# A change to a kernel

A Trainium2 kernel in raw Bass. Each change is traced through the code before it is run; then its result is given, and at the end why.

## The inputs

The reference program's inputs, by name, type and shape:

~~~text
L0_attn_x: float32 [4, 2048, 256]
L0_attn_Wq: float32 [256, 256]
L0_attn_Wk: float32 [256, 256]
L0_attn_Wv: float32 [256, 256]
L0_attn_Wo: float32 [256, 256]
L0_attn_bo: float32 [256]
L0_ffn_w1: float32 [8, 256, 128]
L0_ffn_b1: float32 [8, 128]
L0_ffn_w2: float32 [8, 128, 256]
L0_ffn_b2: float32 [8, 256]
L0_ffn_centroids: float32 [8, 256]
L0_ffn_w_route: float32 [8, 256]
~~~

## The kernel

This version passes the check below. Parts that the changes do not touch are left out, as marked.

~~~python
import math
from collections import namedtuple
from contextlib import ExitStack
import concourse.bass as bass
from concourse import mybir
F32 = mybir.dt.float32
BF16 = mybir.dt.bfloat16
F32R = mybir.dt.float32r
I32 = mybir.dt.int32
ALU = mybir.AluOpType
ACT = mybir.ActivationFunctionType
AX = mybir.AxisListType
P = 128
B, N, D = 4, 2048, 256
H, HD = 16, 16
E, F = 8, 128
CH = 512
NC = N // CH
NCH = B * NC
TT = CH // P
KD = D // P
JH = 4
NG = H // JH
NKB = N // P
R = 3
# ... lines 26 to 28 left out
SIDES = 2
PAIRS = JH // SIDES
ROWS = P // SIDES
# ... lines 32 to 34 left out
AHEAD = 5
GROUPS = B * NG
KEPT = 83968
Engines = namedtuple("Engines", "sync tensor scalar gpsimd vector")
Opening = namedtuple("Opening", "prepare_pe prepare_act prepare_pool prepare_dve route_turned route_read att_highs att_lows x_and_bias "
                                "projected with_input statistics roots norm turned spread routed scores_read scored_back gate scored exped first_product")
def done(n):
    return n + 1 + LEAD
def two_before(n):
    return n - 1 + LEAD
def wait_alone(eng, semaphore, value, passed):
    eng.wait_ge(semaphore, value)
    eng.sem_inc(passed, 1)
def where(eng, flag, value):
    return eng.If(eng.value_load(flag[0:1, 0:1], min_val=0, max_val=1) == value)
def layer_kernel(nc, x, wqkv, wo, bo, w1, b1, w2, b2, lowest, cent, wr, cos, sin, tri, causal, head_mask, ident, out):
    ctx = ExitStack()
    with ctx:
        def sb(name, shape, dt=F32):
            return ctx.enter_context(nc.sbuf_tensor(name, shape, dt))
# ... lines 55 to 61 stand in the diff
        last = nc.sbuf_usable_end // 32 * 32
        sb("kept", [P, (KEPT + 64) // 4])
        kept = Area(nc, first, first + KEPT)
        ident_sb = kept("ident_sb", [P, P])
        load_const(nc, ctx, sb, sem, ident, ident_sb)
        bounded = kept("bounded", [1, 1], I32)
        projection = kept.offset
        weights = ExpertWeights(kept, sem)
        weights.inputs(kept)
        chunks = ChunkInputs(Area(nc, weights.inputs_at, first + KEPT), [sem(f"c_att_loaded{u}") for u in range(2)], x,
                             att_dram)
        attend(nc, ctx, Area(nc, projection, first + KEPT), Area(nc, first + KEPT + 64, last), x, wqkv, cos, sin,
               head_mask, tri, causal, ident_sb, bank, bounded, parts_dram, v_dram, att_dram, chunks,
               Area(nc, chunks.end, first + KEPT), weights, (wo, bo, w1, b1, w2, b2, lowest, cent, wr), out)
class Area:
    def __init__(self, nc, offset, end):
        self.nc, self.offset, self.end = nc, offset, end
    def __call__(self, name, shape, dt=F32):
        t = self.nc.alloc_sbuf_tensor_at(name, shape, dt, offset=self.offset)
        self.offset += (4 * math.prod(shape[1:]) + 31) // 32 * 32
        assert self.offset <= self.end, (name, self.offset, self.end)
        return t
def load_const(nc, ctx, sb, sem, ident, ident_sb):
    loaded = sem("ident_loaded")
    with nc.Block() as block:
        @block.sync
        def _(sp):
            sp.dma_start(ident_sb[:], ident).then_inc(loaded, 16)
            sp.wait_ge(loaded, 16)
class Heads:
# ... lines 92 to 99 stand in the diff
        self.x_sb = [sb(f"c_x_sb{u}", [P, TT, D]) for u in range(2)]
        self.loaded, self.x, self.att_dram, self.end = loaded, x, att_dram, sb.offset
    def load(self, sp, n, u):
        sp.dma_start(self.att_sb[u][:], self.att_dram[bass.ds(n, 1)].rearrange("o (k p) t -> p (o k) t", p=P))\
          .then_inc(self.loaded[u], 16)
        sp.dma_start(self.x_sb[u][:], self.x[bass.ds(n * CH, CH), :].rearrange("(t p) d -> p t d", p=P))\
          .then_inc(self.loaded[u], 16)
LOADS = 2 * SIDES * R + 1
def qk_loads(heads, parts_dram, b, g, t=(slice(0, N), slice(0, N))):
    for to, picked, q in ((heads.q, QPART, 0), (heads.k, KPART, 1)):
        for side in range(SIDES):
            for r, part in enumerate(picked):
                row = side * ROWS + r * HD
                by_head = parts_dram[part, q, bass.ds(b, 1)].rearrange("o (d g j s) t -> s d (o g) j t", g=NG, j=PAIRS, s=SIDES)
                if t[q] is not None:
                    yield (to[row:row + HD, :, t[q]].bitcast(F32),
                           by_head[side, :, bass.ds(g, 1), :, t[q]].rearrange("d o j t -> d (o j) t"))
def load_heads(sp, heads, parts_dram, v_dram, b, g, loaded, queries=slice(0, NC), keys=slice(0, NC)):
    tokens = [None if chunks is None else slice(chunks.start * CH, chunks.stop * CH) for chunks in (queries, keys)]
# ... lines 119 to 127 stand in the diff
        self.bo_sb = sb("c_bo", [P, TT, D])
        self.w1_sb = [sb(f"c_w1{i}", [P, KD, E, F], F32R) for i in range(2)]
        self.b1_sb = sb("c_b1", [P, E])
        self.w2_sb = [sb(f"c_w2{i}", [P, E, D], F32R) for i in range(2)]
        self.b2_in = sb("c_b2_in", [3 * E, D])
        self.lowest_sb = sb("c_lowest", [3 * E, 1])
        self.b2_high = sb("c_b2_high", [3 * E, D], F32R)
        self.b2_sb = sb("c_b2", [3 * E, D], F32R)
        self.cent_sb = sb("c_cent", [E, D])
        self.cent_sq = sb("c_cent_sq", [E, D])
        self.cent_n = sb("c_cent_n", [E, 1])
        self.cent_s = sb("c_cent_s", [E, 1])
        self.cent_half = sb("c_cent_half", [E, 1])
        self.wr_sb = sb("c_wr", [E, D])
        self.loaded = sem("c_weights_loaded")
# ... lines 143 to 153 left out
    def load(self, sp, wo, bo, w1, b1, w2, b2, lowest, cent, wr):
# ... lines 155 to 161 left out
        for to, source in transfers:
            sp.dma_start(to, source).then_inc(self.loaded, 16)
        self.count = len(transfers)
    def highs(self, nc, dve):
# ... lines 166 to 169 left out
        dve.wait_ge(self.loaded, 16 * self.count)
# ... lines 171 to 192 left out
class Part:
    def __init__(self, c, kb, at, off, width):
        self.c, self.kb = c, kb
        self.columns, self.queries = slice(at, at + width), slice(off, off + width)
        self.tokens = slice(c * CH + off, c * CH + off + width)
        self.keys = slice(kb * P, (kb + 1) * P)
class Step:
    def __init__(self, g, *parts):
        self.g, self.parts = g, parts
        self.masked = [p.columns.start // P for p in parts if p.kb >= p.c * TT]
def step_order():
    order = []
    def full(c):
        return [Step(g, Part(c, kb, 0, 0, CH)) for kb in range(c * TT)]
# ... lines 207 to 212 left out
    def alternate(diagonal, blocks):
        for i, block in enumerate(blocks):
# ... lines 215 to 232 left out
UNITS = 8
# ... lines 234 to 238 left out
LATER = NCH - AHEAD
# ... lines 240 to 257 left out
def attend(nc, ctx, kept, area, x, wqkv, cos, sin, head_mask, tri, causal, ident_sb, bank, bounded, parts_dram, v_dram,
# ... lines 259 to 264 left out
    sums = area("b_sums", [P, CH // (2 * HD)])
# ... lines 266 to 277 left out
    f_mv = area("f_mv", [P, TT, 2])
    f_var = area("f_var", [P, TT])
    f_rstd = area("f_rstd", [P, TT])
    minus_half = area("f_minus_half", [P, TT])
    qkv_loaded = [sem(f"b_qkv_loaded{u}") for u in range(2)]
    over_first = Area(nc, area.offset, area.end)
    over_both = Area(nc, area.offset, area.end)
    groups = [Heads(area, qkv_loaded[0], 0)]
    over_first.end = area.offset
    over_probs, over_heads = Area(nc, area.offset, area.end), None
    PB = 8
    probs = [area(f"b_probs{i}", [P, 2, CH]) for i in range(PB)]
    over_probs.end = area.offset
    top = Area(nc, area.end - 4 * (2 * PAIRS * N + NKB * JH * 2 * HD), area.end)
    assert area.offset <= top.offset
# ... lines 293 to 299 stand in the diff
    over_both.end = over_probs.end
    opens, experts_run, experts_out_stored = experts(nc, ctx, chunks, weights, ident_sb, bank, out,
                             {"between": between, "kept": behind_chunks, "first": over_first,
                              "probs": Area(nc, over_probs.offset, over_probs.end),
                              "second": Area(nc, over_heads.offset, over_heads.end)})
    unbounded_run = attend_unbounded(nc, ctx, causal, ident_sb, bank, parts_dram, v_dram, att_dram, groups[1], chunks,
                                     over_both)
    homes = (kept, over_probs)
    x_sb = [homes[u](f"a_x{u}", [P, TT, D]) for u in range(2)]
    xn = [homes[u](f"a_xn{u}", [P, TT, D]) for u in range(2)]
    xnT = [[homes[u](f"a_xnT{u}{i}", [P, KD, CH], F32R) for i in range(2)] for u in range(2)]
    over_w_in = Area(nc, over_probs.offset, over_probs.end)
    w_in = over_probs("a_w_in", [P, KD, 3 * D])
    gram = over_probs("a_gram", [P, NT, KD * P])
    head_sb = over_probs("a_head_mask", [P, D])
    homes = (kept, over_heads)
    cosed = [homes[q](f"a_cosed{q}", [P, KD, CH]) for q in range(2)]
    sined = [homes[q](f"a_sined{q}", [P, KD, CH]) for q in range(2)]
# ... lines 318 to 324 stand in the diff
    gram_step = sem("a_gram_step")
    limits_turned = sem("a_limits_turned")
    weights_loaded = sem("a_weights_loaded")
    angles_loaded = [sem(f"a_angles_loaded{c}") for c in range(NC)]
    x_loaded = [sem(f"a_x_loaded{u}") for u in range(2)]
    consts_set = sem("a_consts_set")
    ln_step = sem("a_ln_step")
    var_ready = sem("a_var_ready")
    std_ready = sem("a_std_ready")
    factors_ready = sem("a_factors_ready")
    shift_ready = sem("a_shift_ready")
    xn_ready = sem("a_xn_ready")
    xnT_summed = sem("a_xnT_summed")
    xnT_high_ready = sem("a_xnT_high_ready")
    xnT_ready = sem("a_xnT_ready")
# ... lines 340 to 350 left out
    v_stored = [sem(f"a_v_stored{u}") for u in range(2)]
# ... lines 352 to 358 left out
    unit_read = sem("f_unit_read")
# ... lines 360 to 378 left out
    for n, step in enumerate(steps):
        for part in step.parts:
            first_of.setdefault((step.g, part.c), n)
            last_of[step.g, part.c] = n
    finished = sorted(last_of, key=last_of.get)
    finished_at = {last_of[chunk]: z for z, chunk in enumerate(finished)}
    group_end = [max(last_of[g, c] for c in range(NC)) for g in range(GROUPS)]
# ... lines 386 to 390 left out
    for n, step in enumerate(steps):
        for part in step.parts:
            chunk = step.g, part.c
# ... lines 394 to 401 left out
        return bank[:, 2 * (r % 3):2 * (r % 3) + 2, :]
    def scores_slot(m):
        return slot(ring_at[True, m])
    def unit_slot(j):
        return slot(ring_at[False, j])
    def batch_and_chunk(n):
        return n // NC, n % NC
    def all_out(sp, at):
        for stored in experts_out_stored:
            sp.wait_ge(stored, 16 * ((at + NCH) // 2 + 1))
    with nc.Block() as block:
        @block.sync
        def _(sp):
            def load_x(n, to, loaded):
# ... lines 416 to 423 stand in the diff
                    sp.dma_start(parts_dram[i, q, b, :, c * CH:(c + 1) * CH].rearrange("(k p) t -> p k t", p=P),
                                 pair[:, i].bitcast(F32)).then_inc(stored, 16)
            def load_angles(c):
                for to, source in ((cos_sb, cos), (sin_sb, sin)):
                    sp.dma_start(to[:, c * CH:(c + 1) * CH], source[:, c * CH:(c + 1) * CH]).then_inc(angles_loaded[c], 16)
            load_x(0, x_sb[0], x_loaded[0])
            sp.dma_start(w_in[:], wqkv.rearrange("(k p) n -> p k n", p=P)).then_inc(weights_loaded, 16)
            load_x(1, x_sb[1], x_loaded[1])
            load_angles(0)
            sp.dma_start(head_sb[:], head_mask).then_inc(head_loaded, 16)
            load_angles(1)
            sp.wait_ge(xn_ready, 1 + LEAD)
            load_x(2, x_sb[0], x_loaded[0])
            load_angles(2)
            load_angles(3)
            sp.dma_start(tri_sb[:], tri).then_inc(tri_loaded, 16)
            def all_stored(n):
                for u in range(2):
                    count = (n - u + 2) // 2
                    sp.wait_ge(parts_stored[u], 16 * STORES * (count + 1))
                    sp.wait_ge(v_stored[u], 16 * (count + 1))
            for n in range(AHEAD):
                u = n % 2
                for later in ((n + 3, n + 4) if n == 0 else (n + 4,)):
                    if later < AHEAD:
                        sp.wait_ge(xn_ready, done(later - 2))
                        load_x(later, x_sb[later % 2], x_loaded[later % 2])
                if n + 3 == AHEAD:
                    sp.wait_ge(xn_ready, done(AHEAD - 1))
                    load_x(AHEAD, x_sb[0], f_x_loaded)
                if n == 4:
                    all_stored(3)
                    load_heads(sp, groups[0], parts_dram, v_dram, 0, 0, groups[0].loaded, slice(3, 4), slice(2, 4))
                sp.wait_ge(v_ready, done(n))
                store_v(n, v_sb[u], v_stored[u])
# ... lines 459 to 461 left out
                if n == 2:
                    all_stored(1)
                    load_heads(sp, groups[0], parts_dram, v_dram, 0, 0, first_loaded, slice(0, 2), slice(0, 2))
                if n == 3:
                    all_stored(2)
                    load_heads(sp, groups[0], parts_dram, v_dram, 0, 0, second_loaded, slice(2, 3), None)
            def load_later(i):
                sp.wait_ge(f_xn_ready, i)
                load_x(AHEAD + i, x_sb[0], f_x_loaded)
            load_later(1)
            all_stored(AHEAD - 1)
            load_heads(sp, groups[1], parts_dram, v_dram, 0, 1, groups[1].loaded)
            def store_chunk(z):
                g, c = finished[z]
                sp.wait_ge(o_ready, z + 1)
                for j in range(JH):
                    row = (g % NG * JH + j) * HD
                    sp.dma_start(att_dram[g // NG * NC + c, row:row + HD, :],
                                 o_norm[z % 2][j * 2 * HD:j * 2 * HD + HD, :]).then_inc(o_stored[z % 2], 16)
            def load_group(g):
                sp.wait_ge(steps_summed, group_end[g - 2] + 1)
                if g % NG == 0:
                    projected = g + NC - AHEAD
# ... lines 485 to 487 left out
                load_heads(sp, groups[g % 2], parts_dram, v_dram, g // NG, g % NG, groups[g % 2].loaded)
            for n in range(len(steps)):
                g, at = place(n)
                if at == 4 and g == GROUPS - 2:
                    sp.wait_ge(weights.low_ready, 1)
                    for k in range(2):
                        sp.wait_ge(o_stored[k], 16 * JH * (NC * NG // 2))
                    for n in range(2):
                        chunks.load(sp, n, n)
                if at == 5 and g >= 1:
                    store_chunk(NC * g - 1)
# ... lines 499 to 505 left out
                if at == 13:
                    store_chunk(NC * g)
                if at == 18 and g < LATER:
                    sp.wait_ge(f_part_low, 2 * g + 1)
                    store_parts(AHEAD + g, 0, parts[0][0], f_parts_stored[0])
                if at == 22:
                    store_chunk(NC * g + 1)
                if at == 28:
                    store_chunk(NC * g + 2)
                if at == 29 and g + 2 < LATER:
                    load_later(g + 2)
                if at == 31 and g < LATER:
                    sp.wait_ge(unit_read, (g + 1) * UNITS)
                    store_v(AHEAD + g, v_sb[0], f_v_stored)
                if at == 33 and g < LATER:
                    sp.wait_ge(f_part_low, 2 * g + 2)
                    store_parts(AHEAD + g, 1, parts[0][1], f_parts_stored[1])
            store_chunk(len(finished) - 1)
            for k in range(2):
                sp.wait_ge(o_stored[k], 16 * JH * len(finished) // 2)
# ... lines 526 to 534 left out
        def _(pe):
# ... lines 536 to 564 left out
            for n in range(AHEAD):
                u = n % 2
                pe.wait_ge(xnT_ready, done(n))
                for t in range(NT):
# ... lines 569 to 575 left out
                    if t == KD - 1 and n + 1 < AHEAD:
# ... lines 577 to 583 left out
            def slot_free(r):
                if r >= 3:
# ... lines 586 to 588 left out
                    else:
                        pe.wait_ge(unit_read, j + 1)
                elif r >= 1:
                    pe.wait_ge((rot_ready[0], k_read)[r - 1], AHEAD + 1)
            def scores(m):
                n, pair = m // 2, m % PAIRS
                g, parts = steps[n].g, steps[n].parts
                c, kb = parts[0].c, parts[0].kb
                if g == 0 and pair == 0:
# ... lines 598 to 601 left out
                    if c == 2 and kb == c * TT:
# ... lines 603 to 606 left out
                for part in parts:
                    for side in range(SIDES):
                        of = slice(side * ROWS, side * ROWS + R * HD)
                        mm = pe.matmul(scores_slot(m)[:, side, part.columns], k_sb[g % 2][of, pair, part.keys],
                                       q_sb[g % 2][of, pair, part.tokens], start=True, stop=True)
                mm.then_inc(scores_summed, 1)
            def outputs(n):
                g, parts = steps[n].g, steps[n].parts
                if steps[n].masked:
                    pe.wait_ge(probs_masked, masks_by[n + 1])
                else:
                    pe.wait_ge(probs_ready, 2 * n + 2)
                for i, part in enumerate(parts):
                    chunk = g, part.c
                    if first_of[chunk] == n:
                        if freed_by[chunk]:
                            pe.wait_ge(o_copied, freed_by[chunk])
                        else:
                            pe.wait_ge(v_ready, done(AHEAD - 1))
                            if half[chunk] == 1:
                                pe.wait_ge(gram_step, 5)
# ... lines 628 to 634 stand in the diff
                if kind == ROUTE:
                    opens.route_turned(pe, to[:, 0, :])
                elif kind in (P0A, P0B):
                    opens.projected(pe, 0, 0, kind - P0A, to[:, 0, :])
                elif kind == T0:
                    opens.turned(pe, 0, 0, to)
                elif kind == ROUTED0:
                    opens.routed(pe, 0, 0, to[:, 0, :])
                elif kind == BACK0:
                    opens.scored_back(pe, 0, to[:, 0, :])
                elif kind in (P1A, P1B):
                    opens.projected(pe, 1, 1, kind - P1A, to[:, 0, :])
                else:
                    opens.turned(pe, 1, 1, to)
            def unit(j):
                i, kind = j // UNITS, j % UNITS
# ... lines 651 to 655 left out
                if kind < Q:
                    pe.wait_ge(f_xn_ready, i + 1)
                    for t in range(TT):
                        mm = pe.transpose(to[:, 0, t * P:(t + 1) * P], xn[0][:, t, kind * P:(kind + 1) * P], ident_sb[:])
                elif kind < V:
                    pe.wait_ge(unit_read, i * UNITS + Q)
                    mm = qk_column(to[:, 0, :], kind - Q, 0)
                else:
                    for t in range(2):
                        mm = v_rows(to[:, 0, t * D:(t + 1) * D], 2 * (kind - V) + t, 0)
# ... lines 666 to 670 left out
            pe.wait_ge(v_ready, done(AHEAD - 1))
# ... lines 672 to 698 left out
        def _(act):
# ... lines 700 to 707 left out
            def normed(n, u):
                act.wait_ge(factors_ready, n + 1)
                act.wait_ge(xn_ready, done(n) - 1)
                for t in range(TT):
                    ins = nc.scalar.activation(shift[:, t], mv[:, t, 0:1], ACT.Copy, scale=rstd[:, 1, t:t + 1])
                ins.then_inc(shift_ready, 1)
                act.wait_ge(shift_ready, n + 1)
                act.wait_ge(xnT_summed, two_before(n))
                for t in range(TT):
                    ins = nc.scalar.activation(xn[u][:, t], x_sb[u][:, t], ACT.Identity, bias=shift[:, t],
                                               scale=rstd[:, 0, t:t + 1])
                ins.then_inc(xn_ready, 1)
            def turned(n, u):
                act.wait_ge(xnT_summed, done(n))
                nc.scalar.copy(xnT[u][0][:], bank[:, 0:KD, :]).then_inc(xnT_high_ready, 1)
            def high(n, u, q):
                act.wait_ge(rot_ready[q], n + 2)
                nc.scalar.copy(parts[u][q][:, 0], rot[u][q][:]).then_inc(part_high, 1)
            def q_high(n, u):
                act.wait_ge(parts_stored[u], 16 * STORES * (n // 2 + 1))
                high(n, u, 0)
            act.wait_ge(consts_set, 4)
            spread(0)
            normed(0, 0)
            spread(1)
            turned(0, 0)
            normed(1, 1)
            spread(2)
            turned(1, 1)
            q_high(0, 0)
            for n in range(AHEAD):
                u = n % 2
                if n + 2 < AHEAD:
                    normed(n + 2, u)
# ... lines 742 to 749 stand in the diff
                    spread(n + 3)
                if n + 2 < AHEAD:
                    turned(n + 2, u)
                if n + 1 < AHEAD:
                    q_high(n + 1, 1 - u)
            act.wait_ge(part_low, done(AHEAD - 2) * 2)
            for m in range(2 * len(steps)):
                act.wait_ge(scores_summed, m + 1)
                if m >= PB:
                    act.wait_ge(steps_summed, (m - PB) // 2 + 1)
                nc.scalar.activation(probs[m % PB][:], scores_slot(m), ACT.Exp, scale=1.0 / HD).then_inc(probs_ready, 1)
                if m % 2 == 1 and place(m // 2) == (GROUPS - 1, 16):
                    opens.exped(act, 0)
                    opens.prepare_act(act)
            act.wait_ge(steps_summed, len(steps))
            experts_run.scalar(act, 0)
            act.wait_ge(gram_step, 8)
            with where(act, bounded, 0):
                unbounded_run.scalar(act)
                experts_run.scalar(act, NCH)
        @block.gpsimd
        def _(pool):
            nc.gpsimd.memset(eps[:], 1e-5).then_inc(consts_set, 1)
            nc.gpsimd.memset(minus_half[:], -0.5).then_inc(consts_set, 1)
# ... lines 774 to 780 stand in the diff
                pool.wait_ge(part_high, n * 2 + q + 1)
                nc.gpsimd.tensor_tensor(parts[u][q][:, 1], rot[u][q][:], parts[u][q][:, 0].bitcast(F32),
                                        ALU.subtract).then_inc(part_low, 1)
            def k_rotated(n, u):
                pool.wait_ge(k_read, n + 2)
                nc.gpsimd.tensor_tensor(rot[u][1][:, 0], cosed[1][:, 0], sined[1][:, 1], ALU.subtract)
                nc.gpsimd.tensor_tensor(rot[u][1][:, 1], cosed[1][:, 1], sined[1][:, 0], ALU.add).then_inc(rot_ready[1], 1)
            pool.wait_ge(weights_loaded, 16)
            nc.gpsimd.tensor_copy(w[0][:], w_in[:]).then_inc(w_high_ready, 1)
            low(0, 0, 0)
            k_rotated(0, 0)
            for n in range(AHEAD):
                u = n % 2
                low(n, u, 1)
                if n + 1 < AHEAD:
                    low(n + 1, 1 - u, 0)
                    k_rotated(n + 1, 1 - u)
            def root(i):
                pool.wait_ge(f_var_ready, i + 1)
                pool.wait_ge(consts_set, 4)
                nc.gpsimd.tensor_tensor(f_rstd[:], f_var[:], minus_half[:], ALU.pow).then_inc(f_rstd_ready, 1)
            def rotated(i, q):
                pool.wait_ge(unit_read, i * UNITS + (K, V)[q])
                if i + q == 0:
                    pool.wait_ge(part_low, done(AHEAD - 1) * 2)
# ... lines 806 to 810 left out
                if i == 0:
                    pool.wait_ge(parts_stored[0], 16 * STORES * ((AHEAD + 1) // 2 + 1))
# ... lines 813 to 820 left out
            def masks(n):
                for m in (2 * n, 2 * n + 1):
                    pool.wait_ge(probs_ready, m + 1)
                    blocks = probs[m % PB][:].rearrange("p s (b q) -> p s b q", q=P)
                    first, last = steps[n].masked[0], steps[n].masked[-1]
                    of = blocks[:, :, first:last + 1:max(last - first, 1), :]
                    nc.gpsimd.tensor_tensor(of, of, tri_sb[:].unsqueeze(2).to_broadcast([P, 2, len(steps[n].masked), P]),
# ... lines 828 to 862 left out
        def _(dve):
# ... lines 864 to 866 left out
            def statistics(n, u):
                dve.wait_ge(x_loaded[u], 16 * (n // 2 + 1))
                for t in range(TT):
                    ins = nc.vector.bn_stats(stats[:, t], x_sb[u][:, t])
                ins.then_inc(ln_step, 1)
                dve.wait_ge(ln_step, n + 1)
                dve.wait_ge(shift_ready, n)
                for t in range(TT):
                    ins = nc.vector.bn_aggr(mv[:, t], stats[:, t])
                ins.then_inc(var_ready, 1)
# ... lines 877 to 884 left out
            def rotate(n, u, q):
                def table(of_angles):
                    c = n % NC
                    return of_angles[:, c * CH:(c + 1) * CH].unsqueeze(1).to_broadcast([P, KD, CH])
                dve.wait_ge(qk_summed, n * 2 + q + 1)
                if q == 0 and n < NC:
# ... lines 891 to 918 left out
            for n in range(AHEAD):
                u = n % 2
                if n + 2 < AHEAD:
# ... lines 922 to 924 left out
                if n + 1 < AHEAD:
                    lows(n + 1, 1 - u)
                if n + 2 < AHEAD:
# ... lines 928 to 930 left out
            def bound():
# ... lines 932 to 938 left out
                nc.vector.tensor_scalar(largest[:, 0:1], within[:, 0:1], (SCORE_BOUND * HD / D) ** 2, None, ALU.is_le)\
# ... lines 940 to 942 left out
            def later_statistics(i):
                dve.wait_ge(f_x_loaded, 16 * (i + 1))
                for t in range(TT):
                    ins = nc.vector.bn_stats(f_stats[:, t], x_sb[0][:, t])
                ins.then_inc(f_ln_step, 1)
                dve.wait_ge(f_ln_step, 2 * i + 1)
                for t in range(TT):
                    ins = nc.vector.bn_aggr(f_mv[:, t], f_stats[:, t])
                ins.then_inc(f_ln_step, 1)
                dve.wait_ge(f_ln_step, 2 * i + 2)
                nc.vector.tensor_scalar(f_var[:], f_mv[:, :, 1], 1e-5, None, ALU.add).then_inc(f_var_ready, 1)
            def later_normed(i):
                dve.wait_ge(f_rstd_ready, i + 1)
                if i == 0:
                    dve.wait_ge(xnT_summed, done(AHEAD - 1))
                else:
                    dve.wait_ge(unit_summed, (i - 1) * UNITS + Q)
                for t in range(TT):
                    ins = nc.vector.tensor_scalar(xn[0][:, t], x_sb[0][:, t], f_mv[:, t, 0:1], f_rstd[:, t:t + 1],
                                                  ALU.subtract, ALU.mult)
                ins.then_inc(f_xn_ready, 1)
            def opening_unit(kind, of):
                if kind == ROUTE:
                    opens.route_read(dve, of[:, 0, :], unit_read)
                elif kind in (P0A, P0B):
                    opens.with_input(dve, 0, 0, kind - P0A, of[:, 0, :], unit_read)
                elif kind == T0:
                    opens.spread(dve, 0, 0, of, unit_read, LATER * UNITS + T0 + 1)
                elif kind == ROUTED0:
                    opens.scores_read(dve, 0, of[:, 0, :], unit_read)
                elif kind == BACK0:
                    opens.gate(dve, 0, 0, 2, of[:, 0, :])
                    opens.scored(dve, 0, unit_read)
                elif kind in (P1A, P1B):
                    opens.with_input(dve, 1, 1, kind - P1A, of[:, 0, :], unit_read)
                else:
                    opens.spread(dve, 1, 1, of, unit_read, LATER * UNITS + T1 + 1)
            def opening(i, at):
# ... lines 981 to 985 left out
                if first and at == 30:
                    opens.statistics(dve, 0, 0, unit_read, LATER * UNITS + P0B + 1)
# ... lines 988 to 1002 left out
                if second and at == 23:
                    opens.statistics(dve, 1, 1, unit_read, LATER * UNITS + P1B + 1)
# ... lines 1005 to 1008 left out
            def unit(j):
                i, kind = j // UNITS, j % UNITS
                of = unit_slot(j)
                if i >= LATER:
                    opening_unit(j - LATER * UNITS, of)
                    return
                dve.wait_ge(unit_summed, j + 1)
                if kind < Q:
                    nc.vector.tensor_copy(xnT[0][0][:, kind], of[:, 0, :]).then_inc(f_xnT_high, 1)
                    dve.wait_ge(f_xnT_high, i * KD + kind + 1)
                    nc.vector.tensor_tensor(xnT[0][1][:, kind], of[:, 0, :], xnT[0][0][:, kind].bitcast(F32), ALU.subtract)\
                      .then_inc(unit_read, 1)
                elif kind < V:
                    q, t = (kind - Q) // KD, (kind - Q) % KD
                    c = (AHEAD + i) % NC
                    if t == 0:
                        dve.wait_ge(f_rot_ready, 2 * i + q)
                    nc.vector.tensor_tensor(cosed[0][:, t], of[:, 0, :], cos_sb[:, c * CH:(c + 1) * CH], ALU.mult)
                    nc.vector.tensor_tensor(sined[0][:, t], of[:, 0, :], sin_sb[:, c * CH:(c + 1) * CH], ALU.mult)\
                      .then_inc(unit_read, 1)
                else:
                    a = kind - V
                    if kind == V:
                        if i == 0:
# ... lines 1033 to 1040 stand in the diff
                dve.wait_ge(steps_summed, last_of[g, c] + 1)
                nc.vector.transpose(o_sb[k][:], bank[:, 6 + half[g, c], :]).then_inc(o_copied, 1)
                dve.wait_ge(o_copied, z + 1)
                by_token = o_sb[k][:].rearrange("p (b r) -> p b r", r=2 * HD)
                nc.vector.reciprocal(sums[:].unsqueeze(2), by_token[:, :, HD:HD + 1]).then_inc(norm_step, 1)
                dve.wait_ge(norm_step, 2 * z + 1)
                nc.vector.tensor_tensor(by_token[:, :, 0:HD], by_token[:, :, 0:HD],
                                        sums[:].unsqueeze(2).to_broadcast([P, CH // (2 * HD), HD]), ALU.mult)\
                  .then_inc(norm_step, 1)
                dve.wait_ge(norm_step, 2 * z + 2)
                if z >= 2:
                    dve.wait_ge(o_stored[k], 16 * JH * (z // 2))
                nc.vector.transpose(o_norm[k][:], o_sb[k][:]).then_inc(o_ready, 1)
            later_statistics(0)
            later_normed(0)
# ... lines 1056 to 1062 left out
                if at == 16 and i + 1 < LATER:
                    later_statistics(i + 1)
                if at == 27 and i + 1 < LATER:
                    later_normed(i + 1)
                if at == 12 and i == LATER + 1:
                    weights.highs(nc, dve)
                if at == 12 and i == LATER + 2:
                    weights.lows(nc, dve)
                opening(i, at)
            normalise(len(finished) - 1)
            experts_run.vector(dve, 0)
            dve.wait_ge(gram_step, 8)
            with where(dve, bounded, 0):
                unbounded_run.vector(dve)
                experts_run.vector(dve, NCH)
# ... lines 1078 to 1084 stand in the diff
    minus_top = sb("g_minus_top", [P, 1])
    probs = sb("g_probs", [P, N])
    probsT = sb("g_probsT", [P, N])
    o_sb = sb("g_o", [2 * HD, P])
    sums = sb("g_sums", [2 * HD, P])
    o_norm = sb("g_on", [2 * HD, P])
    passed = sem("g_passed")
    causal_loaded = sem("g_causal_loaded")
    qkv_loaded = sem("g_qkv_loaded")
    scores_summed = sem("g_scores_summed")
    scores_masked = sem("g_scores_masked")
    top_found = sem("g_top_found")
    top_negated = sem("g_top_negated")
    probs_ready = sem("g_probs_ready")
    probs_turned = sem("g_probs_turned")
# ... lines 1100 to 1106 left out
    GT = JH * NKB
    def over_tiles(eng, group, tile):
        with eng.Fori(0, B) as b:
            with eng.Fori(0, NG) as g:
                i = b * NG + g
                group(b, g, i)
                for j in range(JH):
                    for c in range(NC):
                        for s in range(TT):
                            tile(b, g, j, c, s, i * GT + j * NKB + c * TT + s)
    def none(b, g, i):
        pass
    def sync(sp):
        sp.dma_start(causal_sb[:], causal).then_inc(causal_loaded, 16)
        sp.sem_inc(o_stored, 16)
        def load(b, g, i):
# ... lines 1123 to 1130 stand in the diff
            sp.dma_start(att_dram[bass.ds(b * NC + c, 1), bass.ds(g * JH * HD + j * HD, HD), s * P:(s + 1) * P]
                         .rearrange("o d t -> (o d) t"), o_norm[0:HD, :]).then_inc(o_stored, 16)
        over_tiles(sp, load, store)
        sp.wait_ge(o_stored, 16 * (B * NG * GT + 1))
        for n in range(2):
            chunks.load(sp, n, n)
    def tensor(pe):
        def loaded(b, g, i):
            wait_alone(pe, qkv_loaded, 16 * LOADS * (i + 1), passed)
        def tile(b, g, j, c, s, n):
            of = slice(j % SIDES * ROWS, j % SIDES * ROWS + R * HD)
            for k in range(NC):
                mm = pe.matmul(bank[:, k, :], q_sb[of, j // SIDES, c * CH + s * P:c * CH + (s + 1) * P],
                               k_sb[of, j // SIDES, k * CH:(k + 1) * CH], start=True, stop=True)
            mm.then_inc(scores_summed, 1)
            pe.wait_ge(probs_ready, n + 1)
            for k in range(NKB):
                mm = pe.transpose(bank[:, k // TT, k % TT * P:(k % TT + 1) * P], probs[:, k * P:(k + 1) * P],
                                  ident_sb[:])
# ... lines 1150 to 1156 stand in the diff
    def scalar(act):
        def tile(b, g, j, c, s, n):
            act.wait_ge(top_negated, n + 1)
            nc.scalar.activation(probs[:], scores[:], ACT.Exp, bias=minus_top[:, 0:1]).then_inc(probs_ready, 1)
            act.wait_ge(probs_turned, n + 1)
            nc.scalar.copy(probsT[:].rearrange("p (k t) -> p k t", k=NC), bank[:, 0:NC, :])\
              .then_inc(probsT_ready, 1)
        over_tiles(act, none, tile)
    def vector(dve):
        dve.wait_ge(causal_loaded, 16)
        def tile(b, g, j, c, s, n):
            wait_alone(dve, scores_summed, n + 1, passed)
            nc.vector.scalar_tensor_tensor(
                out=scores[:].rearrange("p (k t) -> p k t", k=NC), in0=bank[:, 0:NC, :], scalar=1.0 / HD,
                in1=causal_sb[:, N - P - s * P - c * CH:2 * N - P - s * P - c * CH].rearrange("p (k t) -> p k t", k=NC),
# ... lines 1172 to 1177 left out
            nc.vector.tensor_copy(o_sb[:], bank[0:2 * HD, 4, 0:P]).then_inc(o_copied, 1)
            wait_alone(dve, o_copied, n + 1, passed)
            nc.vector.stream_shuffle(sums[:], o_sb[:], [HD + r % HD for r in range(2 * HD)])\
# ... lines 1181 to 1188 left out
def experts(nc, ctx, chunks, weights, ident_sb, bank, out, areas):
# ... lines 1190 to 1195 left out
    sb = areas["between"]
# ... lines 1197 to 1211 left out
    kept = sb("c_kept", [P, TT, E])
# ... lines 1213 to 1216 left out
    homes = (areas["kept"], areas["first"])
    att = [[homes[u](f"c_att{u}{i}", [P, KD, CH], F32R) for i in range(2)] for u in range(2)]
    x2 = [homes[u](f"c_x2{u}", [P, TT, D]) for u in range(2)]
    xn = [homes[u](f"c_xn{u}", [P, TT, D]) for u in range(2)]
    sb = areas["first"]
    xnT32 = [sb(f"c_xnT32{u}", [P, KD, CH]) for u in range(2)]
    xnT = [[sb(f"c_xnT{u}{i}", [P, KD, CH], F32R) for i in range(2)] for u in range(2)]
    sb = areas["probs"]
# ... lines 1225 to 1231 left out
    att_loaded = chunks.loaded
    out_stored = [sem(f"c_out_stored{u}") for u in range(2)]
    consts_set = sem("c_consts_set")
# ... lines 1235 to 1280 left out
    def prepare_pool(pool):
        nc.gpsimd.memset(minus_half[:], -0.5).then_inc(consts_set, 1)
        nc.gpsimd.memset(half[:], 0.5).then_inc(consts_set, 1)
# ... lines 1284 to 1298 left out
    def route_read(dve, of, read):
        dve.wait_ge(routeT_summed, 1)
        dve.wait_ge(route_ready, 1)
        nc.vector.tensor_copy(route[:, :, 0:2 * E], of[:, 0:KD * 2 * E].rearrange("p (k e) -> p k e", k=KD))\
# ... lines 1303 to 1322 left out
    def with_input(dve, n, u, half_of, of, read):
# ... lines 1324 to 1326 left out
        nc.vector.tensor_tensor(tiles, of.rearrange("p (b d) -> p b d", b=2), tiles, ALU.add).then_inc(read, 1)
    def statistics(dve, n, u, read, count):
        dve.wait_ge(read, count)
        for t in range(TT):
            ins = nc.vector.bn_stats(stats[:, t], x2[u][:, t])
        ins.then_inc(ln_step, 1)
    def roots(pool, n):
        pool.wait_ge(consts_set, 2)
# ... lines 1335 to 1337 left out
    def norm(dve, n, u, stage):
# ... lines 1339 to 1343 left out
        if stage in (1, 2):
            dve.wait_ge(x2_ready, n + 1)
            for t in HALVES[stage - 1]:
                ins = nc.vector.bn_stats(stats[:, t], x2[u][:, t])
            if stage == 2:
                ins.then_inc(ln_step, 1)
        if stage == 3:
            wait_alone(dve, ln_step, n * LN_STEPS + 1, passed)
            for t in range(TT):
                ins = nc.vector.bn_aggr(mv[:, t], stats[:, t])
            ins.then_inc(ln_step, 1)
# ... lines 1355 to 1360 left out
        if stage in (4, 5):
            for t in HALVES[stage - 4]:
                ins = nc.vector.tensor_scalar(xn[u][:, t], x2[u][:, t], mv[:, t, 0:1], rstd[:, t:t + 1],
                                              ALU.subtract, ALU.mult)
        if stage == 5:
            ins.then_inc(xn_ready, 1)
# ... lines 1367 to 1375 left out
    def spread(dve, n, u, of, read, count):
        dve.wait_ge(xnT_summed, done(n))
        nc.vector.tensor_copy(xnT32[u][:], of).then_inc(read, 1)
# ... lines 1379 to 1389 left out
    def scores_read(dve, n, of, read):
        dve.wait_ge(scoresT_summed, n + 1)
        nc.vector.tensor_copy(scoresT[:], of[:, 0:P]).then_inc(scoresT_ready, 1)
# ... lines 1393 to 1397 left out
    def gate(dve, n, u, stage, of=None):
        def link(ins):
            ins.then_inc(gate_step, 1)
# ... lines 1401 to 1411 left out
        if stage == 2:
            dve.wait_ge(scores_summed, n + 1)
            link(nc.vector.tensor_copy(scored[:], of[:, P:2 * P].rearrange("p (t e) -> p t e", t=TT)[:, :, 0:2 * E]))
        if stage == 3:
            for t in range(TT):
                ins = nc.vector.scalar_tensor_tensor(out=logits[:, t], in0=scored[:, t, 0:E],
                                                     scalar=length[u][:, t:t + 1],
                                                     in1=scored[:, t, E:2 * E], op0=ALU.mult, op1=ALU.add)
            link(ins)
        if stage == 4:
            for t in range(TT):
                ins = nc.vector.max(top[:, t], logits[:, t])
            link(ins)
        if stage == 5:
            link(nc.vector.tensor_tensor(shifted[:], logits[:], top[:, :, 0:1].to_broadcast([P, TT, E]), ALU.subtract))
        if stage == 6:
            link(nc.vector.tensor_tensor(kept[:], logits[:], top[:, :, 1:2].to_broadcast([P, TT, E]), ALU.is_ge))
        if stage == 7:
            dve.wait_ge(exps_ready, n + 1)
            link(nc.vector.tensor_tensor(kept[:], kept[:], exps[:], ALU.mult))
        if stage == 8:
            link(nc.vector.tensor_reduce(total[:], kept[:], AX.X, ALU.add))
        if stage == 9:
            link(nc.vector.reciprocal(total[:], total[:]))
        if stage == 10:
            nc.vector.tensor_tensor(gates[u][:], kept[:], total[:].unsqueeze(2).to_broadcast([P, TT, E]),
# ... lines 1438 to 1462 left out
    def sync(sp, at):
# ... lines 1464 to 1471 left out
        def body(i, u, chunk, n, ahead):
# ... lines 1473 to 1477 left out
            sp.dma_start(out[bass.ds(chunk * CH, CH), :].rearrange("(t p) d -> p t d", p=P), y[u][:])\
              .then_inc(out_stored[u], 16)
        over_chunks(sp, at, body, apart=2)
# ... lines 1481 to 1542 left out
    def scalar(act, at):
        def att_highs(n, i, u):
            act.wait_ge(att_loaded[u], 32 * (i + 1))
            act.wait_ge(o_summed, 2 * (n - 1))
            nc.scalar.copy(att[u][0][:], att_sb[u][:]).then_inc(att_high, 1)
        def spread_out(n, u):
            act.wait_ge(xnT_summed, done(n))
            nc.scalar.copy(xnT[u][0][:], bank[:, 4:4 + KD, :]).then_inc(xnT_high_ready, 1)
            nc.scalar.copy(xnT32[u][:], bank[:, 4:4 + KD, :]).then_inc(xnT_high_ready, 1)
        def scores_out(n):
            act.wait_ge(scoresT_summed, n + 1)
            nc.scalar.copy(scoresT[:], bank[:, 2, 0:P]).then_inc(scoresT_ready, 1)
        def hidden(n, e):
# ... lines 1556 to 1561 left out
            nc.scalar.copy(hid[0][:, e, :], hid32[e % HB][:]).then_inc(hid_high, 1)
# ... lines 1563 to 1574 left out
        def body(i, u, chunk, n, ahead):
            for e in range(E):
# ... lines 1577 to 1580 left out
                if e == 0:
                    act.wait_ge(gatesT_summed, n + 1)
                    nc.scalar.copy(gatesT[:], bank[0:3 * E, 2, :]).then_inc(gatesT_ready, 1)
# ... lines 1584 to 1616 left out
    def vector(dve, at):
# ... lines 1618 to 1621 left out
        def add(n, i, u, m):
# ... lines 1623 to 1626 left out
            if e < E:
                for t in (2 * a, 2 * a + 1):
                    ins = nc.vector.scalar_tensor_tensor(
# ... lines 1630 to 1632 left out
            else:
                if a == 0:
                    dve.wait_ge(out_stored[u], 16 * (i + 1))
                ins = nc.vector.tensor_tensor(y[u][:, 2 * a:2 * a + 2],
                                              bank[:, Y_BANKS[m % 3], :].rearrange("p (b d) -> p b d", b=2),
                                              acc[u][:, 2 * a:2 * a + 2], ALU.add)
            ins.then_inc(y_added, 1)
# ... lines 1640 to 1663 left out
def kernel(**inputs):
# ... lines 1665 to 1669 left out
    inv_freq = (np.float32(1.0) / np.power(np.float32(10000.0), np.arange(0, HD, 2, dtype=np.float32) / np.float32(HD)))
# ... lines 1671 to 1674 left out
    halves = np.arange(D).reshape(H, HD // 2, 2).transpose(2, 1, 0).ravel()
    tri = (np.arange(P)[None, :] >= np.arange(P)[:, None]).astype(np.float32)
    causal = np.where(np.arange(2 * N - P)[None, :] - (N - P) <= np.arange(P)[:, None], 0.0, -10000.0).astype(np.float32)
    arrays = {
        "x": f("L0_attn_x").reshape(B * N, D),
# ... lines 1680 to 1689 left out
    aps = {k: nc.dram_tensor(k, a.shape, mybir.dt.from_np(a.dtype), kind="ExternalInput").ap() for k, a in arrays.items()}
    out = nc.dram_tensor("out", (B * N, D), F32, kind="ExternalOutput").ap()
    layer_kernel(nc, **aps, out=out)
    r = run_bass_kernel_spmd(nc, [arrays], core_ids=[0])
    return r.results[0]["out"].reshape(B, N, D)
~~~

## The check

Each version is built for the chip and then run in the instruction-level simulator with its race detector on. The run must end, and the outputs must be finite and agree with the reference within bounds. A version can fail by a data race, a semaphore race, a deadlock, NaN or inf, wrong values, a read of memory that it has not written, or a refusal by the build. The simulator fills memory that was never written with NaN and refuses most reads of bytes that still belong to an earlier tile.

## Change 1, to the kernel above

~~~diff
--- before.py
+++ after.py
@@ -55,7 +55,7 @@
         def sem(name):
             return ctx.enter_context(nc.semaphore(name))
         parts_dram = nc.dram_tensor("parts_dram", (2, 2, B, D, N), F32, kind="Internal").ap()
-        v_dram = nc.dram_tensor("v_dram", (B, P, NG, NKB, JH * 2 * HD), F32, kind="Internal").ap()
+        v_dram = nc.dram_tensor("v_dram", (B, P, NG, NC, HD * TT * JH), F32, kind="Internal").ap()
         att_dram = nc.dram_tensor("att_dram", (NCH, D, CH), F32, kind="Internal").ap()
         bank = ctx.enter_context(nc.psum_tensor("bank", [P, 8, CH], F32))
         first = (nc.sbuf_base + 31) // 32 * 32
@@ -92,8 +92,10 @@
     def __init__(self, sb, loaded, u):
         self.q = sb(f"b_q{u}", [P, PAIRS, N], F32R)
         self.k = sb(f"b_k{u}", [P, PAIRS, N], F32R)
-        self.v = sb(f"b_v{u}", [P, NKB, JH, 2 * HD])
+        self.v = sb(f"b_v{u}", [P, NC, 2 * HD, TT * JH])
         self.loaded = loaded
+    def values(self, kb, j):
+        return self.v[:, kb // TT, :, kb % TT * JH + j]
 class ChunkInputs:
     def __init__(self, sb, loaded, x, att_dram):
         self.att_sb = [sb(f"c_att_sb{u}", [P, KD, CH]) for u in range(2)]
@@ -119,9 +121,7 @@
     for to, source in qk_loads(heads, parts_dram, b, g, tokens):
         sp.dma_start(to, source).then_inc(loaded, 16)
     if keys is not None:
-        blocks = slice(keys.start * TT, keys.stop * TT)
-        sp.dma_start(heads.v[:, blocks].rearrange("p k j r -> p (k j r)"),
-                     v_dram[b, :, g, blocks].rearrange("p k r -> p (k r)")).then_inc(loaded, 16)
+        sp.dma_start(heads.v[:, keys, 0:HD].rearrange("p c d r -> p c (d r)"), v_dram[b, :, g, keys]).then_inc(loaded, 16)
 class ExpertWeights:
     def __init__(self, sb, sem):
         self.wo_sb = [sb(f"c_wo{i}", [P, KD, D], F32R) for i in range(2)]
@@ -293,7 +293,7 @@
     between = Area(nc, area.offset, top.offset)
     over_heads = Area(nc, top.offset, top.end)
     groups.append(Heads(top, qkv_loaded[1], 1))
-    q_sb, k_sb, v_heads = [h.q for h in groups], [h.k for h in groups], [h.v for h in groups]
+    q_sb, k_sb, v_heads = [h.q for h in groups], [h.k for h in groups], [h.values for h in groups]
     w = [kept(f"a_w{i}", [P, KD, 3 * D], F32R) for i in range(2)]
     cos_sb = kept("cos_sb", [P, N])
     sin_sb = kept("sin_sb", [P, N])
@@ -318,7 +318,7 @@
     rot = [[kept("a_rot00", [P, KD, CH]), over_heads("a_rot01", [P, KD, CH])],
            [over_w_in("a_rot10", [P, KD, CH]), over_heads("a_rot11", [P, KD, CH])]]
     parts = [[homes[u](f"a_parts{u}{q}", [P, 2, KD, CH], F32R) for q in range(2)] for u in range(2)]
-    v_sb = [homes[u](f"a_v{u}", [P, NG, TT, JH, 2 * HD]) for u in range(2)]
+    v_sb = [homes[u](f"a_v{u}", [P, NG, HD, TT * JH]) for u in range(2)]
     passed = sem("a_passed")
     head_loaded = sem("a_head_loaded")
     gram_summed = sem("a_gram_summed")
@@ -416,8 +416,7 @@
                 sp.dma_start(to[:], x[n * CH:(n + 1) * CH, :].rearrange("(t p) d -> p t d", p=P)).then_inc(loaded, 16)
             def store_v(n, v, stored):
                 b, c = batch_and_chunk(n)
-                sp.dma_start(v_dram[b, :, :, c * TT:(c + 1) * TT, :].rearrange("p g t r -> p g (t r)"),
-                             v[:].rearrange("p g t j r -> p g (t j r)")).then_inc(stored, 16)
+                sp.dma_start(v_dram[b, :, :, c], v[:].rearrange("p g d r -> p g (d r)")).then_inc(stored, 16)
             def store_parts(n, q, pair, stored):
                 b, c = batch_and_chunk(n)
                 for i in range(2):
@@ -628,7 +627,7 @@
                     more = any(later.c == part.c for later in parts[i + 1:])
                     for j in range(JH):
                         mm = pe.matmul(bank[2 * HD * j:2 * HD * (j + 1), 6 + half[chunk], part.queries],
-                                       v_heads[g % 2][:, part.kb, j, :], probs[(2 * n + j // 2) % PB][:, j % 2, part.columns],
+                                       v_heads[g % 2](part.kb, j), probs[(2 * n + j // 2) % PB][:, j % 2, part.columns],
                                        start=(first_of[chunk] == n), stop=(last_of[chunk] == n and not more))
                 mm.then_inc(steps_summed, 1)
             def opening_unit(kind, to):
@@ -742,8 +741,8 @@
                 act.wait_ge(v_summed, n + 1)
                 act.wait_ge(v_stored[u], 16 * (n // 2 + 1))
                 for a in range(2):
-                    ins = nc.scalar.copy(v_sb[u][:, :, 2 * a:2 * a + 2, :, 0:HD],
-                                         bank[:, 6 + a, :].rearrange("p (t g j d) -> p g t j d", t=2, g=NG, j=JH))
+                    ins = nc.scalar.copy(v_sb[u][:, :, :, 2 * a * JH:2 * (a + 1) * JH].rearrange("p g d (t j) -> p g d t j", j=JH),
+                                         bank[:, 6 + a, :].rearrange("p (t g j d) -> p g d t j", t=2, g=NG, j=JH))
                 ins.then_inc(v_ready, 1)
                 high(n, u, 1)
                 if n + 3 < AHEAD:
@@ -774,7 +773,7 @@
             pool.sem_inc(part_low, LEAD * 2)
             pool.sem_inc(rot_ready[1], 1)
             for u in range(2):
-                nc.gpsimd.memset(v_sb[u][:, :, :, :, HD:2 * HD], 1.0).then_inc(consts_set, 1)
+                nc.gpsimd.memset(groups[u].v[:, :, HD:2 * HD], 1.0).then_inc(consts_set, 1)
                 pool.sem_inc(parts_stored[u], 16 * STORES)
                 pool.sem_inc(v_stored[u], 16)
             def low(n, u, q):
@@ -1033,8 +1032,9 @@
                             dve.wait_ge(v_stored[0], 16 * ((AHEAD + 1) // 2 + 1))
                         else:
                             dve.wait_ge(f_v_stored, 16 * i)
-                    nc.vector.tensor_copy(v_sb[0][:, :, 2 * a:2 * a + 2, :, 0:HD],
-                                          of[:, 0, :].rearrange("p (t g j d) -> p g t j d", t=2, g=NG, j=JH)).then_inc(unit_read, 1)
+                    nc.vector.tensor_copy(
+                        v_sb[0][:, :, :, 2 * a * JH:2 * (a + 1) * JH].rearrange("p g d (t j) -> p g d t j", j=JH),
+                        of[:, 0, :].rearrange("p (t g j d) -> p g d t j", t=2, g=NG, j=JH)).then_inc(unit_read, 1)
             def normalise(z):
                 g, c = finished[z]
                 k = z % 2
@@ -1078,7 +1078,7 @@
 def attend_unbounded(nc, ctx, causal, ident_sb, bank, parts_dram, v_dram, att_dram, heads, chunks, sb):
     def sem(name):
         return ctx.enter_context(nc.semaphore(name))
-    q_sb, k_sb, v_sb = heads.q, heads.k, heads.v
+    q_sb, k_sb = heads.q, heads.k
     causal_sb = sb("g_causal", [P, 2 * N - P])
     scores = sb("g_scores", [P, N])
     top = sb("g_top", [P, 1])
@@ -1123,8 +1123,8 @@
             wait_alone(sp, o_stored, 16 * (i * GT + 1), passed)
             for to, source in qk_loads(heads, parts_dram, b, g):
                 sp.dma_start(to, source).then_inc(qkv_loaded, 16)
-            sp.dma_start(v_sb[:].rearrange("p k j r -> p (k j r)"),
-                         v_dram[bass.ds(b, 1), :, bass.ds(g, 1)].rearrange("o p e k r -> (o p e) (k r)"))\
+            sp.dma_start(heads.v[:, :, 0:HD].rearrange("p c d r -> p c (d r)"),
+                         v_dram[bass.ds(b, 1), :, bass.ds(g, 1)].rearrange("o p e c r -> (o p e) c r"))\
               .then_inc(qkv_loaded, 16)
         def store(b, g, j, c, s, n):
             wait_alone(sp, o_ready, n + 1, passed)
@@ -1150,7 +1150,7 @@
             mm.then_inc(probs_turned, 1)
             pe.wait_ge(probsT_ready, n + 1)
             for k in range(NKB):
-                mm = pe.matmul(bank[0:2 * HD, 4, 0:P], v_sb[:, k, j, :], probsT[:, k * P:(k + 1) * P],
+                mm = pe.matmul(bank[0:2 * HD, 4, 0:P], heads.values(k, j), probsT[:, k * P:(k + 1) * P],
                                start=(k == 0), stop=(k == NKB - 1))
             mm.then_inc(o_summed, 1)
         over_tiles(pe, loaded, tile)
~~~

### Trace

1. The diff, in order.
- `v_dram` goes from (B, P, NG, NKB, 128) to (B, P, NG, NC, 256).
- `Heads.v` goes to [P, NC, 2·HD, TT·JH], with an accessor `values(kb, j)`.
- `load_heads` fills only rows `0:HD` of each chunk.
- `v_heads` becomes a list of accessors.
- Staging `v_sb[u]` goes to [P, NG, HD, TT·JH], with no room for ones.
- `store_v` writes the new layout.
- The output matmul takes `v_heads[g % 2](part.kb, j)`.
- The ScalarE copy out of banks 6 and 7 is permuted.
- The Pool memset of ones moves from `v_sb[u]` to `groups[u].v[:, :, HD:2 * HD]`, still incrementing `consts_set`.
- The VectorE copy in `unit` is permuted.
- The unbounded path loads and reads the new layout.

2. Index agreement. In batch-chunk n, half a, the source is `(t g j d)` and the target column is 2·a·JH + t·JH + j.
- For a=1, t=1, j=2 the column is 8+4+2 = 14. `values` at kb = 4c+3, j = 2 reads 3·4+2 = 14.
- First trip: kb 0, j 0 gives column 0 of chunk 0. Last: kb 15, j 3 gives chunk 3, column 15.
- `store_v` moves 256 floats (d r) per g into `v_dram[b, :, g, c]`, and the load puts those 256 into `v[:, c, 0:HD]`, also 16·16 = 256 floats.

The indices match.

3. Is the permuted copy a legal operand? The PSUM read in order g d t j has steps 64, 1, 256, 16 and counts 4, 16, 2, 4: four free dims besides the partition. The Trainium skill's SBUF page gives an operand a 4-D layout of step and count pairs, with the partition count carried separately as active channels, so four free dims fit. The output collapses to step 16 count 64 and step 1 count 8. The stationary operand is [P, 32] with step 16, a single free dim. The GpSimd memset targets SBUF. Nothing here is refused on the printed rules.

4. DMA shapes. Store: [P, 4, 256] on both sides. Load with `keys=slice(2, 4)`: [P, 2, 256] on both sides. The destination's chunk step is 512 floats inside one partition, and dim 0 is the partition. Unbounded: `(o p e) c r` is [128, 4, 256], matching `heads.v[:, :, 0:HD]`. Counts per load stay at 12+1, so `LOADS = 13` holds.

5. Who writes the ones of group 0? Pool does, once, at the start. `groups[0]` comes from `area` before `over_probs` starts, so `over_probs` tiles begin behind it. Loads touch only rows 0:HD. ScalarE passes `consts_set >= 4` (eps, minus_half and two memsets: 1+1+2 = 4) before its first work, and the PE reads probs that ScalarE produced later. Until its last group is done, the printed lines write no other tile over `b_v0`. The ones of group 0 stand and are ordered.

6. Who writes the ones of group 1, and do they last? `groups[1]` is allocated from `top`, whose size is 4·(2·2·2048 + 16·4·32) = 40960 bytes. Relative to `top.offset`:
- `b_q1` is 0..16384;
- `b_k1` is 16384..32768;
- `b_v1` is 32768..40960.

In `b_v1` each chunk takes 32·16·4 = 2048 bytes, values in the first 1024 and ones in the second. The ones lie at 33792..34816, 35840..36864, 37888..38912 and 39936..40960.

7. `over_heads = Area(nc, top.offset, top.end)` starts at the same place. With `homes = (kept, over_heads)` the allocations run:
- `a_cosed1` 0..4096 and `a_sined1` 4096..8192;
- `a_rot01` 8192..12288 and `a_rot11` 12288..16384;
- `a_parts10` 16384..24576 and `a_parts11` 24576..32768;
- `a_v1` at 32768, now 4·16·16·4 = 4096 bytes, so 32768..36864.

Thus `a_v1` covers chunks 0 and 1 of `b_v1`, including both their ones ranges. The ranges of chunks 2 and 3 stay clear.

8. Order of the writes. Pool writes the ones before its main work, and ScalarE waits for `consts_set` 4. ScalarE then copies projected v into `v_sb[1]` at n=1 and again at n=3. Each trip writes both halves a, that is all 16 columns for all g and d, so all 4096 bytes. After n=3 the ones of chunk 0 hold `v_sb[1]` floats 256..511 (g=1, batch chunk 3), and the ones of chunk 1 hold g=3 (floats 768..1023).

9. Does anything write ones there again? `load_heads(sp, groups[1], ...)` follows `all_stored(AHEAD - 1)` and fills only `heads.v[:, keys, 0:HD]`. No printed line repeats the memset. The old version carried ones inside `v_sb`, through `v_dram`, back into `b_v1`, so every load restored them; that carriage is gone. Later odd groups g = 3, 5, ..., 15 reload rows 0:HD only and inherit the same stale rows.

10. Is this instead a race? Memset and ScalarE copy are ordered by `consts_set`. The last `v_sb[1]` write goes through `v_ready`, the store and `v_stored[1]`, which `all_stored(4)` waits for: u=1 gives count (4−1+2)//2 = 2 and 16·3 = 48, that is the initial 16 plus the stores of n=1 and n=3. The group load and the PE follow. All accesses are ordered. The bytes are initialised and finite, so NaN fill does not enter.

11. Effect. For group 1, query chunk 0 uses kb 0..3, all in chunk 0. Rows HD..2·HD of its PSUM output become the probabilities times other values of v instead of their sum. `normalise` takes `reciprocal` of `by_token[:, :, HD:HD + 1]`, so the divisor is a signed sum of unrelated v entries. For token 0 with only key 0 the quotient is v / v′ instead of v. An exact zero is improbable, so results stay finite but far off. Query chunks 2 and 3 mix stale rows from chunks 0 and 1 with true ones from 2 and 3. Half of all groups are affected.

12. Remaining places. The unbounded path uses the same `groups[1]` and would inherit this, but runs only when `bounded` is 0. VectorE's later copies write `v_sb[0]` in `kept`, clear of group 1. Staging shrank, so space only improves.

13. Weighing. Layout, operand dims, DMA counts and semaphores close. The overlap of `a_v1` with the once-written ones of `b_v1` is certain on every schedule and ordered, so the forecast is finite attention outputs with wrong normalisers for every odd group, which carry into `out`.

Verdict before the run: it gives wrong values (chance of passing: 4 in 100).

### Result

The version read memory that it had not written, or went out of bounds.

~~~text
RuntimeError: Attempt to read data for sbuf tensor b_v1_127 (id: 68) accessed memory that's potentially conflicting with
  - a_v1_212 (line 80, 
~~~

## Trying a fix

Steps 7 to 9 found it. `b_v1_127` (id 68) is group 1's `v`, whose ones lie under `a_v1_212`, allocated at line 80 in `Area`; the message is cut there. The moved memset needs to follow `a_v1`'s last store; the unbounded path likely needs fresh ones too.

~~~diff
--- before.py
+++ after.py
@@ -470,4 +470,5 @@
             load_later(1)
             all_stored(AHEAD - 1)
+            sp.wait_ge(consts_set, 5)
             load_heads(sp, groups[1], parts_dram, v_dram, 0, 1, groups[1].loaded)
             def store_chunk(z):
@@ -774,5 +775,5 @@
             pool.sem_inc(rot_ready[1], 1)
             for u in range(2):
-                nc.gpsimd.memset(groups[u].v[:, :, HD:2 * HD], 1.0).then_inc(consts_set, 1)
+                nc.gpsimd.memset(groups[0].v[:, u * NC // 2:(u + 1) * NC // 2, HD:2 * HD], 1.0).then_inc(consts_set, 1)
                 pool.sem_inc(parts_stored[u], 16 * STORES)
                 pool.sem_inc(v_stored[u], 16)
@@ -795,4 +796,6 @@
                     low(n + 1, 1 - u, 0)
                     k_rotated(n + 1, 1 - u)
+            pool.wait_ge(v_stored[1], 16 * (AHEAD // 2 + 1))
+            nc.gpsimd.memset(groups[1].v[:, :, HD:2 * HD], 1.0).then_inc(consts_set, 1)
             def root(i):
                 pool.wait_ge(f_var_ready, i + 1)
@@ -1165,4 +1168,5 @@
     def vector(dve):
         dve.wait_ge(causal_loaded, 16)
+        nc.vector.memset(heads.v[:, :, HD:2 * HD], 1.0)
         def tile(b, g, j, c, s, n):
             wait_alone(dve, scores_summed, n + 1, passed)
~~~

The wait for 48 on `v_stored[1]` puts group 1's ones behind both stores of `a_v1`, and the wait for 5 on `consts_set` puts its load behind them. Two half memsets of group 0 keep the early count at 4, and the fifth increment follows those in Pool order. No wait closes a cycle. The risk is an unprinted use of `consts_set` or of the overlaid bytes, or a value fault that the refusal hid. Chance of passing: 84 in 100.

The patched version passed the check.

The run confirms that group 1's ones, written after both stores of `a_v1`, survive to their reads; the patched version was not run on a chip. It is a cure. Pool's later work now waits for those stores. "whose ones lie under" is too wide: chunks 2 and 3 are clear. The VectorE memset in `attend_unbounded` rests on a guess at left-out lines; no run tested it alone, and the printed output does not show whether the passing run entered that branch.

## Why change 1 failed

The deciding rule is the check's: most reads of bytes that still belong to an earlier tile are refused, this one among them. Before the change, each load of group 1 rewrote the whole tile, ones included, so it was its own again before the PE read it.

A chip would be harmed too: by the code, projected v would stand in for ones and corrupt the divisor in `normalise`. That is not run.

The trace in hindsight. Steps 7 to 9 found the overlap, and their byte ranges recount correctly. Step 10 stopped short at "The bytes are initialised and finite, so NaN fill does not enter." That sentence holds, but the step tested for a race and NaN and not for ownership, which the check also tests. Step 9 already had the evidence: after `a_v1` was written, nothing wrote the ones again under the name `b_v1`. Step 13 therefore forecast finite wrong values, although the run is refused at the read. Step 11's wrong divisor describes what the chip would compute, not what the checker reports first.

Step 12's remark on the unbounded path concerns a branch entered only when `bounded` is 0. The patched version writes the ones again there; whether later tiles touch them before that is not settled by the printed lines.

To carry over. When a constant that used to travel with each load becomes a once-written part of a tile, compare its byte ranges with every tile laid over that space and find which tile wrote them last before each read. In this checker, most reads of bytes last written under another tile's name are refused, before their wrong values can reach an output.
